# A change to a kernel

A Trainium2 kernel in raw Bass. Each change is traced through the code before it is run; then its result is given, and at the end why.

## The inputs

From the reference program:

~~~python
kernel_name = 'mk_flamingo_gated_d2_seqx_r4_99f862'
~~~

The reference program's inputs, by name, type and shape:

~~~text
x: float32 [4, 512, 512]
ctx_2048: float32 [4, 512, 512]
g_xattn: float32 [2]
g_ffn: float32 [2]
L0_ffn_w_gate: float32 [512, 8]
L0_ffn_wi_0: float32 [8, 512, 256]
L0_ffn_wi_1: float32 [8, 512, 256]
L0_ffn_wo: float32 [8, 256, 512]
L1_xattn_decay: float32 []
L1_xattn_W_in: float32 [512, 512]
L1_xattn_b_in: float32 [512]
L1_xattn_W_out: float32 [512, 512]
L1_xattn_b_out: float32 [512]
L1_xattn_gamma: float32 [512]
L1_xattn_beta: float32 [512]
L1_ffn_Wr: float32 [512, 64]
L1_ffn_router_bias: float32 [64]
L1_ffn_Wg: float32 [64, 512, 128]
L1_ffn_Wu: float32 [64, 512, 128]
L1_ffn_Wd: float32 [64, 128, 512]
L1_ffn_Sg: float32 [2, 512, 512]
L1_ffn_Su: float32 [2, 512, 512]
L1_ffn_Sd: float32 [2, 512, 512]
~~~

## The kernel

This version passes the check below. Parts that the changes do not touch are left out, as marked.

~~~python
from contextlib import ExitStack
import concourse.bass as bass
from concourse import mybir
F32 = mybir.dt.float32
F32R = mybir.dt.float32r
BF16 = mybir.dt.bfloat16
I32 = mybir.dt.int32
U32 = mybir.dt.uint32
ALU = mybir.AluOpType
ACT = mybir.ActivationFunctionType
AX = mybir.AxisListType
P = 128
B, SEQ, D = 4, 512, 512
TILES = B * SEQ // P
TPB = SEQ // P
DB = D // P
HEAD = 64
E0, M0 = 8, 256
E1, H1, TOP1, CAP1 = 64, 128, 4, 128
NSH, HSH = 2, 512
LN_EPS = 1e-5
E0_STRIDE = B * SEQ + P
L0_TILES = (B * SEQ * 2 + E0 * (P - 1)) // P
DUMMY_ROW = E0 * E0_STRIDE
TAB0_ROWS = DUMMY_ROW + E0 * P
ZERO_CHUNKS = 2 * E0
W_RING = 12
W_EARLY = 9
X_RING = 8
X_EARLY = 4
# ... lines 31 to 36 stand in the diff
        if alone:
            eng.wait_ge(sem, alone)
        eng.wait_ge(sem, value)
    elif value > 0:
        eng.wait_ge(sem, value)
# ... lines 42 to 45 left out
def valid(*tiles, n=TILES):
    return all(not isinstance(k, int) or 0 <= k < n for k in tiles)
def steps(eng, step, n, ring, lead, tail):
    first, last = max(-(-lead // ring), -(-4 // ring)), (n - lead) // ring
# ... lines 50 to 56 left out
def build(nc, A, out):
    ctx = ExitStack()
    with ctx:
        def sb(name, shape, dt=F32, c=ctx, side=None):
            return c.enter_context(nc.sbuf_tensor(name, shape, dt, side=side))
        bank = [ctx.enter_context(nc.psum_tensor(f"bank{n}", [P, 512], F32)) for n in range(8)]
        x_sb = sb("x_sb", [P, TILES, D])
        ident = sb("ident", [P, P])
        identb = sb("identb", [P, P], BF16)
        onesb = sb("onesb", [P, P], BF16)
        before = sb("before", [P, P], BF16)
        iota_e = sb("iota_e", [P, E1])
        base0 = sb("base0", [P, E0])
# ... lines 70 to 73 left out
        slot0 = sb("slot0", [P, TILES, 2], I32)
        take0 = sb("take0", [P, TILES, 2], I32)
        shared_space = ExitStack()
        summary = sb("summary", [P, B, D], F32, shared_space)
        shared_space.close()
        split_space = sb("split_space", [P, B * D], F32R)
        mstate = sb("mstate", [P, DB, B])
        tinfo = sb("tinfo", [1, L0_TILES, 2], I32)
        bin_col = sb("bin_col", [P, DB])
# ... lines 83 to 88 stand in the diff
        sums1 = nc.dram_tensor("sums1", (B * SEQ, D), F32, kind="Internal").ap()
        out_rows = out.rearrange("b t d -> (b t) d")
        out_begun = ctx.enter_context(nc.semaphore("out_begun"))
        arena0 = ExitStack()
        later = ExitStack()
        with arena0:
            w01 = sb("w01", [P, E0 * DB, 2 * M0], F32, arena0, "right")
# ... lines 96 to 101 stand in the diff
            scattered0 = [ctx.enter_context(nc.semaphore(f"scattered_{n}")) for n in ("even", "odd")]
# ... lines 103 to 105 left out
                T["zeros"] = sb("zeros", [P, XW], F32, held)
                T["chosen"] = sb("chosen", [P, 2, E0], BF16, held)
                T["ccol"] = sb("ccol", [P, 2, TPB], F32, held)
                T["ucol"] = sb("ucol", [P, DB, B], F32, held)
                T["ones"] = sb("ones", [P, E0], F32, held)
                T["win"], T["wout"] = (sb(n, [P, DB, D], F32, held) for n in ("win", "wout"))
# ... lines 112 to 135 left out
def attention(nc, A, T):
    c = ExitStack()
    with c:
        def sb(name, shape, dt=F32):
            return c.enter_context(nc.sbuf_tensor(name, shape, dt))
        def sem(name):
            return c.enter_context(nc.semaphore(name))
        x_sb, bank = T["x_sb"], T["bank"]
        ident, identb, onesb, before = T["ident"], T["identb"], T["onesb"], T["before"]
        gates, iota_e, base0, rowid = T["gates"], T["iota_e"], T["base0"], T["rowid"]
        w01, wo0, s_w0, s_zero1 = T["w01"], T["wo0"], T["s_w0"], T["s_zero1"]
        zeros, chosen = T["zeros"], T["chosen"]
# ... lines 148 to 153 left out
        attn = sb("attn", [P, D])
        numer = sb("numer", [P, D])
        xnT = sb("xnT", [P, DB, P])
# ... lines 157 to 167 left out
        mask = sb("mask", [P, 2, E0], BF16)
        rows = sb("rows", [P, E0])
        junk = sb("junk", [P, 2, E0])
        slotf = sb("slotf", [P, 2])
# ... lines 172 to 193 stand in the diff
        k_hi, k_lo, q_parts = (parts.enter_context(nc.sbuf_tensor(n, [P, 2, 2, D], F32R)) for n in ("k_hi", "k_lo", "q_parts"))
# ... lines 195 to 200 left out
        pm_full, pm_read = sem("pm_full"), sem("pm_read")
# ... lines 202 to 208 stand in the diff
        s_full, p_ready, p_used, qk_done = sem("s_full"), sem("p_ready"), sem("p_used"), sem("qk_done")
        sums_ready, po_read, x1_ready = sem("sums_ready"), sem("po_read"), sem("x1_ready")
        xnT_full, xnT_ready = sem("xnT_full"), sem("xnT_ready")
        lg_full, mask_ready, pos_full, pos_read = sem("lg_full"), sem("mask_ready"), sem("pos_full"), sem("pos_read")
        slot_ready = sem("slot_ready")
        scattered = T["scattered0"]
        pS, pO, pM, pT = bank[0:2], bank[2:6], bank[6], bank[7]
        x_v = A["x"].rearrange("b (t p) d -> p (b t) d", p=P)
        ctx_at = [T["wout"][:, n, :] for n in range(4)] + [ctx_late[:, n, :] for n in range(TILES - 4)]
        c_v = A["ctx_2048"].rearrange("b (t p) d -> p (b t) d", p=P)
        first_rough = (pM, pO[2], pO[3], pT)
        NA = 3
        SMALL = 16 * 4
# ... lines 222 to 228 stand in the diff
            at = A["ctx_2048"].rearrange("b (g h c) d -> (b g) h c d", h=2, c=HEAD)
            src = at[t] if isinstance(t, int) else at[bass.ds(t, 1)].rearrange("o h c d -> h (o c) d")
# ... lines 231 to 238 left out
        def pad(eng, experts_):
            eng.wait_ge(pad_ready, 1)
            for e in experts_:
                first = eng.value_load(padrow[0:1, e:e + 1], min_val=0, max_val=TAB0_ROWS - P)
                eng.dma_start(T["tab0"][bass.ds(first, P), :], zeros[:, 0:D]).then_inc(T["s_padded"], 16)
        @block.sync
        def _(sp):
            sp.dma_start(x_sb[:, 0:NA, :], x_v[:, 0:NA, :]).then_inc(s_xA, 16)
# ... lines 247 to 252 left out
            sp.dma_start(x_sb[:, NA:, :], x_v[:, NA:, :]).then_inc(s_xB, 16)
# ... lines 254 to 261 stand in the diff
            wo0_v = wo0[:].rearrange("p (e b) d -> p e b d", e=E0)
            def pick(t, u):
                return t[u] if isinstance(u, int) else t[bass.ds(u, 1)].rearrange("o r d -> (o r) d")
            def behind(u):
                at = [w01_v[:, u, :, 0:M0], w01_v[:, u, :, M0:2 * M0], wo0_v[:, u]] if isinstance(u, int) else [
                    x.rearrange("p o b m -> p (o b) m") for x in (
                        w01_v[:, bass.ds(u, 1), :, 0:M0], w01_v[:, bass.ds(u, 1), :, M0:2 * M0], wo0_v[:, bass.ds(u, 1)])]
                for x, name in zip(at, ("L0_ffn_wi_0", "L0_ffn_wi_1", "L0_ffn_wo")):
                    sp.dma_start(x, pick(A[name], u).rearrange("(b p) m -> p b m", p=P)).then_inc(s_w0, 16)
                for n in range(2):
                    chunk = t1[u * 2 + n] if isinstance(u, int) else \
                        t1[bass.ds(u * 2 + n, 1)].rearrange("o p r d -> p (o r) d")
                    sp.dma_start(chunk, zeros[:].unsqueeze(1).broadcast_to(
                        [P, E1 * CAP1 // (ZERO_CHUNKS * P), XW])).then_inc(s_zero1, 16)
# ... lines 276 to 282 stand in the diff
                    sp.wait_ge(k_lo_ready, t - 1)
                    load_k(sp, t, n)
                    if n == 0:
# ... lines 286 to 294 stand in the diff
            sp.wait_ge(k_lo_ready, TILES)
            load_context(0)
            sp.wait_ge(qk_done, TILES)
            for n in range(1, 4):
# ... lines 299 to 305 stand in the diff
            nc.gpsimd.memset(onesb[:], 1.0)
            nc.gpsimd.memset(zeros[:], 0.0)
            pool.drain()
# ... lines 309 to 315 stand in the diff
            nc.gpsimd.memset(power[:], -0.5)
            nc.gpsimd.iota(iota_e[:], [[1, E1]], base=0, channel_multiplier=0, allow_small_or_imprecise_dtypes=True)
            nc.gpsimd.iota(base0[:], [[E0_STRIDE, E0]], base=0, channel_multiplier=0,
                           allow_small_or_imprecise_dtypes=True)
            nc.gpsimd.iota(T["base1"][:], [[CAP1, E1]], base=0, channel_multiplier=0,
                           allow_small_or_imprecise_dtypes=True)
# ... lines 322 to 328 stand in the diff
            pool.drain()
# ... lines 330 to 344 left out
            for i in range(-3, TILES + 3):
# ... lines 346 to 351 left out
                if i == TILES + 2:
                    pool.wait_ge(pad_ready, 1)
                    for e in range(6, E0):
                        nc.gpsimd.indirect_dma_start(T["tab0"], bass.IndirectOffsetOnAxis(padrow[:, e:e + 1], 0),
                                                     zeros[:, 0:D], None).then_inc(T["s_padded_too"], 16)
                if valid(i + 2):
                    s = i % 2
                    need(pool, q_split, i + 2)
                    nc.gpsimd.tensor_scalar(q[:], x_sb[:, i + 2, :], ln1[:, s, 0:1], ln1[:, s, 1:2],
                                            ALU.mult, ALU.add).then_inc(q_ready, 1)
                if valid(i + 1):
                    low_half(i + 1, 0)
                if valid(i - 1):
                    pool.wait_ge(po_read, i)
# ... lines 366 to 375 stand in the diff
                    pool.drain()
# ... lines 377 to 396 left out
        @block.tensor
# ... lines 398 to 414 stand in the diff
                    last.then_inc(ctx_summed, 1)
            def counts():
                nc.tensor.matmul(pS[0][:, 0:E0], onesb[:], mask[:, (TILES - 1) % 2, :], start=True, stop=False)
# ... lines 418 to 423 stand in the diff
                last.then_inc(sum_full, 1)
            def context_columns():
                pe.wait_ge(urow_ready, 1)
# ... lines 427 to 432 stand in the diff
                    for part in (k_hi, k_lo):
                        last = nc.tensor.matmul(pS[h][:], part[:, s, h, sb_ * P:sb_ * P + P], q_parts[:, s, h, :],
# ... lines 435 to 455 left out
            def step(i, u, odd):
                s, o = odd, 1 - odd
# ... lines 458 to 466 stand in the diff
                        need(pe, po_read, i - 1)
                        pe.wait_ge(v_loaded[s], u * 32 + 32)
                    for h in range(2):
# ... lines 470 to 473 left out
# ... lines 474 to 486 stand in the diff
                        if b == 0:
                            need(pe, q_split, i + 2)
# ... lines 489 to 501 stand in the diff
# ... lines 502 to 504 left out
                    if b == 2 and valid(i - 2):
                        need(pe, xnT_ready, i - 1)
                        for d in range(DB):
                            last = nc.tensor.matmul(pT[:, 0:E0], xnT[:, d, :], wg[:, d, :],
# ... lines 509 to 516 stand in the diff
            nc.scalar.activation(decay[0:1, 1:2], decay[0:1, 0:1], ACT.Exp, scale=-1.0)
            nc.scalar.activation(gates[:], graw[:], ACT.Tanh).then_inc(gates_ready, 1)
            def step(i, u, odd):
                s, o = odd, 1 - odd
                for b in range(4):
# ... lines 522 to 552 left out
                    if b == 3 and valid(i - 1):
# ... lines 554 to 556 left out
# ... lines 557 to 567 stand in the diff
            def state_weights():
                dve.wait_ge(gates_ready, 1)
                nc.vector.tensor_scalar(decay[0:1, 2:3], decay[0:1, 1:2], 1.0, None, ALU.add)
# ... lines 571 to 578 stand in the diff
# ... lines 579 to 583 left out
                last.then_inc(wsel_ready, 1)
# ... lines 585 to 595 left out
            def choose(k, s):
                dve.drain()
                nc.vector.max_index(i8[:], m8[:], logits[:])
                nc.vector.tensor_copy(row(T["top0"], k), m8[:, 0:2])
                dve.drain()
                nc.vector.tensor_copy(idxf[:], i8[:, 0:2])
                dve.drain()
                for c_ in range(2):
                    nc.vector.tensor_scalar(onehot[:, c_, :], iota_e[:, 0:E0], idxf[:, c_:c_ + 1], None, ALU.is_equal)
                dve.drain()
                nc.vector.tensor_tensor(mask[:, s, :], onehot[:, 0, :], onehot[:, 1, :],
                                        ALU.add).then_inc(mask_ready, 1)
            def place(k, s):
# ... lines 609 to 617 left out
                nc.vector.tensor_copy(row(T["slot0"], k), slotf[:]).then_inc(slot_ready, 1)
            def step(i, u, odd):
                s, o = odd, 1 - odd
                if isinstance(i, int) and i == NA - 3:
# ... lines 622 to 627 stand in the diff
                        rough_max(i + 1, o, m)
                    if m < 3 and valid(i - 1):
                        dve.drain()
                        need(dve, sums_ready, i)
                        cols_ = (slice(0, D // 2), slice(D // 2, 3 * D // 4), slice(3 * D // 4, D))[m]
                        last = nc.vector.reciprocal(attn[:, cols_], attn[:, cols_])
                        if m != 1:
# ... lines 635 to 641 stand in the diff
                        nc.vector.bn_stats(bn[:, 1, :], row(x_sb, i + 3))
                    if m == 4 and cols:
                        a, z = cols[0], cols[-1] + 1
# ... lines 645 to 650 stand in the diff
                            nc.vector.bn_aggr(mv[:, n, :], bn[:, n, :])
                        dve.drain()
# ... lines 653 to 662 stand in the diff
# ... lines 663 to 666 left out
                nc.vector.tensor_copy(padrow[:], padf[:]).then_inc(pad_ready, 1)
                nc.vector.tensor_scalar(nti[:], nti[:], 7, None, ALU.logical_shift_right)
                dve.drain()
                nc.vector.tensor_copy(ntf[:], nti[:])
# ... lines 671 to 684 stand in the diff
                dve.drain()
                nc.vector.scalar_tensor_tensor(trow[:], tskip[:], float(P), trow[:], ALU.mult, ALU.add)
# ... lines 687 to 706 stand in the diff
                dve.drain()
                dve.wait_ge(s_bias, 32)
# ... lines 709 to 716 stand in the diff
        def sb(name, shape, dt=F32):
            return c.enter_context(nc.sbuf_tensor(name, shape, dt))
        def sem(name):
            return c.enter_context(nc.semaphore(name))
        bank, ident, tinfo, w01, wo0 = T["bank"], T["ident"], T["tinfo"], T["w01"], T["wo0"]
# ... lines 722 to 730 left out
# ... lines 731 to 736 stand in the diff
# ... lines 737 to 741 left out
        pX, pH, pI, pY = bank[0:2], bank[2:4], bank[4:6], bank[6:8]
        winT, ucol, mstate, bin_col = T["win"], T["ucol"], T["mstate"], T["bin_col"]
        mrow = T["wout"][0:B, 0, :]
        mrow_full, mrow_ready = sem("m_row_full"), sem("m_row_ready")
        block = c.enter_context(nc.Block(no_gpsimd_drain=True))
# ... lines 747 to 791 left out
        def _(pe):
            def step(i, u, q):
                s, o = q % 2, 1 - q % 2
                if valid(i + 1, n=N):
# ... lines 796 to 798 left out
# ... lines 799 to 804 stand in the diff
                        for part, (x, w) in enumerate(((x_hi, up_hi), (x_lo, up_hi), (x_hi, up_lo))):
# ... lines 806 to 820 left out
                if valid(i - 1, n=N):
                    need(pe, inT_ready, i)
                    need(pe, y_ready, i - 2)
                    for m in range(MB):
                        need(pe, dn_lo_ready, (i - 1) * MB + (m + 1))
                        for part, (h, w) in enumerate(((in_hi, dn_hi), (in_lo, dn_hi), (in_hi, dn_lo))):
# ... lines 827 to 841 stand in the diff
            act.wait_ge(T["s_w0"], 16 * 3 * E0)
            def first_half(i):
                need(act, half_used, i)
                e = expert(act, tinfo, i)
                nc.scalar.copy(up_hi[:, 0:HALF, :], blocks(w01, e * DB, HALF)).then_inc(up_hi_ready, 1)
                return e
            def second_half(e):
                nc.scalar.copy(up_hi[:, HALF:DB, :], blocks(w01, e * DB + HALF, HALF)).then_inc(up_hi_ready, 1)
# ... lines 850 to 875 left out
        def _(dve):
# ... lines 877 to 881 left out
            def step(i, u, q):
# ... lines 883 to 891 left out
                if valid(i + 1, n=N):
                    need(dve, x_hi_ready, i + 2)
# ... lines 894 to 902 stand in the diff
                if valid(i, n=N):
                    need(dve, g_ready, i + 1)
                    need(dve, inT_full, i - 1)
                    nc.vector.tensor_tensor(inter[:, s, :], act_g[:], pH[s][:, M0:2 * M0],
# ... lines 907 to 918 stand in the diff
def middle(nc, A, T):
    c = ExitStack()
    with c:
        def sb(name, shape, dt=F32):
            return c.enter_context(nc.sbuf_tensor(name, shape, dt))
        def sem(name):
            return c.enter_context(nc.semaphore(name))
        x_sb, bank, ident, onesb, before = T["x_sb"], T["bank"], T["ident"], T["onesb"], T["before"]
        gates, iota_e, summary = T["gates"], T["iota_e"], T["summary"]
        flat_hi, flat_lo, w_hi, w_lo = T["flat_hi"], T["flat_lo"], T["w_hi"], T["w_lo"]
        stage = T["stage_gate"][:], T["stage_up"]
        top0, take0 = T["top0"], T["take0"]
        pX, pL, pC, pG, pU = bank[0:2], bank[2], bank[3], bank[4:6], bank[6:8]
        pY = pG + pU
# ... lines 933 to 954 left out
        mask = sb("mask1", [P, TPB, E1], BF16)
        chosen = T["chosen1"]
        junk = sb("junk1", [P, TPB * TOP1, E1])
        posf = sb("posf", [P, TPB * TOP1])
        woutT, mstate = summary, T["mstate"]
# ... lines 960 to 982 left out
        lg_full, mask_ready, pos_full, pos_read = (sem(n) for n in (
            "lg1_full", "mask1_ready", "pos1_full", "pos1_read"))
# ... lines 985 to 992 left out
        block = c.enter_context(nc.Block(no_gpsimd_drain=True))
# ... lines 994 to 1134 left out
            def positions(g):
                need(pe, mask_ready, g + 1)
                need(pe, pos_read, g)
                for j in range(TPB):
                    nc.tensor.matmul(places_of(j), before[:], mask[:, j, :], start=True, stop=False)
                    for i in range(j):
                        nc.tensor.matmul(places_of(j), onesb[:], mask[:, i, :], start=False, stop=False)
                    last = nc.tensor.matmul(places_of(j), onesb[:], chosen[:], start=False, stop=True)
                last.then_inc(pos_full, 1)
# ... lines 1144 to 1293 left out
            def choose(g):
                need(dve, lg_full, g * TPB + TPB)
                nc.vector.tensor_tensor(logits[:], pL[:, 0:TPB * E1].rearrange("p (j e) -> p j e", j=TPB),
                                        bias_r[:].unsqueeze(1).broadcast_to([P, TPB, E1]), ALU.add)
                dve.drain()
                for j in range(TPB):
                    nc.vector.max(m8[:, j, :], logits[:, j, :])
                dve.drain()
                for j in range(TPB):
                    nc.vector.max_index(i8[:, j, :], m8[:, j, :], logits[:, j, :])
                nc.vector.tensor_tensor(wt1[:], m8[:, :, 0:TOP1], m8[:, :, 0:1].broadcast_to([P, TPB, TOP1]),
                                        ALU.subtract).then_inc(less_max, 1)
                dve.drain()
# ... lines 1307 to 1610 left out
def experts(nc, A, T):
    c = ExitStack()
    with c:
        def sb(name, shape, dt=F32):
            return c.enter_context(nc.sbuf_tensor(name, shape, dt))
        def sem(name):
            return c.enter_context(nc.semaphore(name))
        bank, ident = T["bank"], T["ident"]
        x_sb, hidden, w_sd = T["x_sb"], T["hidden"], T["w_sd"]
        RING = 8
        loaded = T["s_w1"]
        slots = [expert_slot(T, n) for n in range(W_RING)]
# ... lines 1623 to 1638 left out
        added = [sem(f"m1_added_{n}") for n in range(SUMS)]
        xT_full, xT_ready, h_full, g_ready, h_ready = (sem(n) for n in (
            "m1_xT_full", "m1_xT_ready", "m1_h_full", "m1_g_ready", "m1_h_ready"))
        y_full, y_ready = sem("m1_y_full"), sem("m1_y_ready")
        down_hi_ready, down_lo_ready = sem("m1_down_hi_ready"), sem("m1_down_lo_ready")
        back_full, back_read = sem("shared_back_full"), sem("shared_back_read")
        pX, pH, pY, pB = bank[0:2], bank[2:4], bank[4:6], bank[6:8]
        CHUNKS = SharedExperts.CHUNKS
        BACK = 4
        LATE = TPB - AT_ONCE
        late_hidden, FIRST_LATE = T["late_hidden"], (B - 2) * TPB + AT_ONCE
        JOIN = BACK + LATE * CHUNKS + 5
# ... lines 1651 to 1657 stand in the diff
# ... lines 1658 to 1680 left out
        def _(pool):
            pool.wait_ge(T["out_begun"], 16 * B)
            for e in range(E1):
                if e == JOIN:
                    pool.wait_ge(back_read, LATE)
                    pool.wait_ge(added[e % SUMS], entries(e) - 16)
                    nc.gpsimd.dma_start(T["out_rows"].rearrange("(t p) d -> p t d", p=P)[:, FIRST_LATE:FIRST_LATE + LATE, :],
                                        x_sb[:, FIRST_LATE:FIRST_LATE + LATE, :],
                                        accum_op=ALU.add).then_inc(added[e % SUMS], 16)
                if e >= SUMS:
                    pool.wait_ge(added[e % SUMS], entries(e))
                pool.wait_ge(y_ready, e + 1)
                nc.gpsimd.indirect_dma_start(
                    tables[e % SUMS], bass.IndirectOffsetOnAxis(token[:, e % META:e % META + 1], 0), y[:, e % RING, :], None,
                    bounds_check=B * SEQ - 1, oob_is_err=False, compute_op=ALU.add).then_inc(added[e % SUMS], 16)
            for s in range(SUMS):
# ... lines 1697 to 1707 stand in the diff
                s, o = i % 2, 1 - i % 2
# ... lines 1709 to 1757 left out
        def _(dve):
            for i in range(E1 + 1):
# ... lines 1760 to 1778 left out
                if i >= 1:
                    dve.wait_ge(y_full, i)
                    if i > RING:
                        dve.wait_ge(added[(i - 1 - RING) % SUMS], entries(i - 1 - RING + SUMS))
                    m = (i - 1) % META
                    nc.vector.tensor_scalar(y[:, (i - 1) % RING, :], pY[o][:], weight[:, m:m + 1], None,
                                            ALU.mult).then_inc(y_ready, 1)
                if back_at(i - 1) and back_at(i - 1)[1] == CHUNKS - 1:
# ... lines 1787 to 1790 left out
# ... lines 1791 to 1797 stand in the diff
        self.nc, self.T = nc, T
        n = self.CHUNKS
        self.g = c.enter_context(nc.sbuf_tensor(f"sh_gate_{tag}", [P, 2, SEQ], F32))
        self.up_full, self.g_ready, self.h_ready, self.y_full, self.y_read = (
            c.enter_context(nc.semaphore(f"sh_{s}_{tag}")) for s in ("up_full", "g_ready", "h_ready", "y_full", "y_read"))
    def up(self, pe, c, n, gate, up, cols, fresh, split=None):
        nc, T = self.nc, self.T
# ... lines 1805 to 1845 left out
def kernel(**inputs):
# ... lines 1847 to 1852 left out
    for name in INPUTS:
# ... lines 1854 to 1857 left out
        A[name] = nc.dram_tensor(f"in_{name}", a.shape, mybir.dt.from_np(a.dtype), kind="ExternalInput").ap()
    for name in ("W_in", "W_out"):
        a = np.ascontiguousarray(arrays[f"in_L1_xattn_{name}"].T)
        arrays[f"in_{name}_turned"] = a
        A[f"{name}_turned"] = nc.dram_tensor(f"in_{name}_turned", a.shape, F32, kind="ExternalInput").ap()
    turned = arrays["in_ctx_2048"].reshape(TILES, 2, HEAD, TPB, P).transpose(0, 4, 1, 3, 2)
    arrays["in_ctx_by_column"] = np.ascontiguousarray(turned)
    A["ctx_by_column"] = nc.dram_tensor("in_ctx_by_column", turned.shape, F32, kind="ExternalInput").ap()
# ... lines 1866 to 1869 left out
~~~

## The check

Each version is built for the chip and then run in the instruction-level simulator with its race detector on. The run must end, and the outputs must be finite and agree with the reference within bounds. A version can fail by a data race, a semaphore race, a deadlock, NaN or inf, wrong values, a read of memory that it has not written, or a refusal by the build. The simulator fills memory that was never written with NaN and refuses most reads of bytes that still belong to an earlier tile.

## Change 1, to the kernel above

~~~diff
--- before.py
+++ after.py
@@ -31,6 +31,7 @@
 XW = D + 16
 NO_TOKEN = 1 << 20
 SUMS = 2
+EARLY_ROWS = 1
 AT_ONCE = 1
 def need(eng, sem, value, alone=0):
     if not isinstance(value, int):
@@ -83,6 +84,8 @@
         power1 = sb("power", [P, TPB])
         tokens1 = sb("tokens", [P, TILES], I32)
         chosen1 = sb("chosen1", [P, E1], BF16)
+        ntf0 = sb("ntf", [P, E0])
+        padrow0 = sb("padrow", [P, E0], I32)
         tab0 = nc.dram_tensor("tab0", (TAB0_ROWS, D), F32, kind="Internal").ap()
         ytab0 = nc.dram_tensor("ytab0", (L0_TILES * P, D), F32, kind="Internal").ap()
         tab1 = nc.dram_tensor("tab1", (E1 * CAP1, XW), F32, kind="Internal").ap()
@@ -96,6 +99,7 @@
             wo0 = sb("wo0", [P, E0 * (M0 // P), D], F32, arena0, "right")
             s_w0 = arena0.enter_context(nc.semaphore("weights0_loaded"))
             s_padded = ctx.enter_context(nc.semaphore("table0_padded"))
+            ucol_ready = ctx.enter_context(nc.semaphore("ucol_ready"))
             s_padded_too = ctx.enter_context(nc.semaphore("table0_padded_too"))
             s_zero1 = ctx.enter_context(nc.semaphore("table1_zeroed"))
             s_win = ctx.enter_context(nc.semaphore("w_in_loaded"))
@@ -172,22 +176,19 @@
         wg = sb("wg", [P, DB, E0])
         graw = sb("graw", [P, 4])
         ccol, ucol, ones = T["ccol"], T["ucol"], T["ones"]
-        flip = xnT[:, 0, :]
+        flip = sb("flip", [P, P])
         decay = sb("decay", [1, 4])
         kdec = sb("kdec", [1, 1])
         invt = sb("invt", [1, 1])
-        crow = attn[0:1, :]
+        crow = sb("crow", [1, SEQ])
         wsel = sb("wsel", [P, B, TPB, B])
         urow = sb("urow", [B, D])
-        padf, padrow = sb("padf", [P, E0]), sb("padrow", [P, E0], I32)
-        cnt, ntf, nti = sb("cnt", [P, E0]), sb("ntf", [P, E0]), sb("nti", [P, E0], I32)
+        padf, padrow = sb("padf", [P, E0]), T["padrow0"]
+        cnt, ntf, nti = sb("cnt", [P, E0]), T["ntf0"], sb("nti", [P, E0], I32)
         cum = sb("cum", [1, E0])
         texp, tskip, trow = (sb(n, [1, L0_TILES]) for n in ("texp", "tskip", "trow"))
         csum = sb("csum", [P, 1])
-        usum = sb("usum", [P, 4 * TILES])
-        big = sb("big", [P, L0_TILES * E0])
-        past = big[0:1, 0:L0_TILES * E0].rearrange("p (t e) -> p t e", e=E0)
-        slots = usum[:, 2 * TILES:4 * TILES]
+        past = sb("past", [1, L0_TILES, E0])
         iota_i = iota_e[0:1, 0:L0_TILES]
         bin_col, woutT = T["bin_col"], T["summary"]
         parts = ExitStack()
@@ -202,7 +203,7 @@
         k_hi_ready, k_lo_ready, q_ready = sem("k_hi_ready"), sem("k_lo_ready"), sem("q_ready")
         q_hi_ready, q_split, recip_ready = sem("q_hi_ready"), sem("q_split"), sem("recip_ready")
         var_ready, ln2_ready, xn_ready = sem("var_ready"), sem("ln2_ready"), sem("xn_ready")
-        ctx_loaded = [sem(f"ctx_loaded_{n}") for n in range(2)]
+        ctx_loaded = [sem(f"ctx_loaded_{n}") for n in range(TILES // 4)]
         ctx_summed, ln_done = sem("ctx_summed"), sem("ln_done")
         cnt_full, pad_ready, sum_full = sem("cnt_full"), sem("pad_ready"), sem("weights_sum_full")
         s_bias = sem("summary_bias_loaded")
@@ -222,7 +223,7 @@
         crow_ready, col_full, col_ready = sem("crow_ready"), sem("col_full"), sem("col_ready")
         wsel_ready = sem("wsel_ready")
         urow_ready, uT_full = sem("urow_ready"), sem("uT_full")
-        block = c.enter_context(nc.Block())
+        block = c.enter_context(nc.Block(no_gpsimd_drain=True))
         def rough_bank(k, m):
             return first_rough[m % len(first_rough)] if isinstance(k, int) and k == 0 else pM
         def load_k(eng, t, slot):
@@ -254,8 +255,6 @@
             for t in range(2):
                 load_v(sp, t, t)
             sp.wait_ge(consts_ready, 1)
-            sp.dma_start(T["tab0"][DUMMY_ROW:, :].rearrange("(r p) d -> p r d", p=P),
-                         zeros[:, 0:D].unsqueeze(1).broadcast_to([P, E0, D])).then_inc(s_zero1, 16)
             t1 = T["tab1"].rearrange("(n r p) d -> n p r d", p=P, n=ZERO_CHUNKS)
             sums = T["sums1"].rearrange("(n r p) d -> n p r d", p=P, n=E0)
             w01_v = w01[:].rearrange("p (e b) m -> p e b m", e=E0)
@@ -276,7 +275,6 @@
                 chunk = sums[u] if isinstance(u, int) else sums[bass.ds(u, 1)].rearrange("o p r d -> p (o r) d")
                 sp.dma_start(chunk, zeros[:, 0:D].unsqueeze(1).broadcast_to(
                     [P, B * SEQ // (E0 * P), D])).then_inc(s_zero1, 16)
-            behind(0)
             with sp.Fori(1, TILES // 2) as u:
                 for n in range(2):
                     t = u * 2 + n
@@ -286,9 +284,12 @@
                         behind(u)
                     sp.wait_ge(p_used, u * 16 + (n * 8 - 8))
                     load_v(sp, t, n)
+            behind(0)
+            sp.dma_start(T["tab0"][DUMMY_ROW:, :].rearrange("(r p) d -> p r d", p=P),
+                         zeros[:, 0:D].unsqueeze(1).broadcast_to([P, E0, D])).then_inc(s_zero1, 16)
             def load_context(n):
                 for t in range(4 * n, 4 * n + 4):
-                    sp.dma_start(ctx_at[t], c_v[:, t, :]).then_inc(ctx_loaded[min(n, 1)], 16)
+                    sp.dma_start(ctx_at[t], c_v[:, t, :]).then_inc(ctx_loaded[n], 16)
             sp.dma_start(woutT[:], A["W_out_turned"].rearrange("(b p) d -> p b d", p=P)).then_inc(s_bias, 16)
             sp.dma_start(bin_col[:], A["L1_xattn_b_in"].rearrange("(b p) -> p b", p=P),
                          allow_slow_non_contiguous=True).then_inc(s_bias, 16)
@@ -299,7 +300,7 @@
                 load_context(n)
             sp.wait_ge(p_used, 8 * TILES)
             sp.dma_start(T["win"][:], A["W_in_turned"].rearrange("(b p) d -> p b d", p=P)).then_inc(T["s_win"], 16)
-            pad(sp, range(0, 4))
+            pad(sp, range(0, 3))
         @block.gpsimd
         def _(pool):
             nc.gpsimd.memset(ident[:], 0.0)
@@ -309,7 +310,7 @@
             nc.gpsimd.iota(zeros[:, D:D + 1].bitcast(I32), [[0, 1]], base=NO_TOKEN, channel_multiplier=1)
             nc.gpsimd.memset(vT[:, :, :, 1, :], 1.0)
             nc.gpsimd.memset(chosen[:], 0.0)
-            nc.gpsimd.memset(flip, 0.0)
+            nc.gpsimd.memset(flip[:], 0.0)
             nc.gpsimd.memset(ones[:], 1.0)
             nc.gpsimd.memset(invt[:], 1.0 / SEQ)
             nc.gpsimd.memset(wsel[:], 0.0)
@@ -322,7 +323,7 @@
             nc.gpsimd.iota(rowid[:], [[0, 1]], base=0, channel_multiplier=1, allow_small_or_imprecise_dtypes=True)
             pool.drain()
             nc.gpsimd.affine_select(ident[:], ident[:], [[-1, P]], ALU.not_equal, 1.0, base=0, channel_multiplier=1)
-            nc.gpsimd.affine_select(flip, flip, [[1, P]], ALU.not_equal, 1.0, base=1 - P, channel_multiplier=1)
+            nc.gpsimd.affine_select(flip[:], flip[:], [[1, P]], ALU.not_equal, 1.0, base=1 - P, channel_multiplier=1)
             nc.gpsimd.affine_select(before[:], onesb[:], [[1, P]], ALU.is_ge, 0.0, base=-1, channel_multiplier=-1)
             pool.drain()
             nc.gpsimd.tensor_copy(identb[:], ident[:])
@@ -366,10 +367,13 @@
                     for n in range(2):
                         cols_ = slice(n * D // 2, (n + 1) * D // 2)
                         pool.wait_ge(recip_ready, 2 * i + n - 1)
-                        nc.gpsimd.tensor_tensor(attn[:, cols_], attn[:, cols_], numer[:, cols_], ALU.mult)
-                    pool.drain()
-                    nc.gpsimd.tensor_tensor(x_sb[:, i - 1, :], x_sb[:, i - 1, :], attn[:],
-                                            ALU.add).then_inc(x1_ready, 1)
+                        last = nc.gpsimd.tensor_tensor(attn[:, cols_], attn[:, cols_], numer[:, cols_], ALU.mult)
+                    if i == TILES:
+                        last.then_inc(x1_ready, 1)
+                    else:
+                        pool.drain()
+                        nc.gpsimd.tensor_tensor(x_sb[:, i - 1, :], x_sb[:, i - 1, :], attn[:],
+                                                ALU.add).then_inc(x1_ready, 1)
                 if valid(i + 1):
                     low_half(i + 1, 1)
                 if valid(i + 2) and i < 0:
@@ -398,17 +402,18 @@
         def _(pe):
             pe.wait_ge(consts_ready, 1)
             pe.wait_ge(s_small, SMALL)
-            pe.wait_ge(crow_ready, 1)
-            for j in range(TPB):
-                last = nc.tensor.matmul(pM[:, j:j + 1], crow[0:1, j * P:j * P + P], ones[0:1, 0:1], start=True, stop=True)
-            last.then_inc(col_full, 1)
-            pe.wait_ge(col_ready, 1)
-            nc.tensor.matmul(pM[:, 0:TPB], flip, ccol[:, 0, :], start=True, stop=True).then_inc(col_full, 1)
-            pe.wait_ge(wsel_ready, 1)
+            def decay_column():
+                pe.wait_ge(crow_ready, 1)
+                for j in range(TPB):
+                    last = nc.tensor.matmul(pM[:, j:j + 1], crow[0:1, j * P:j * P + P], ones[0:1, 0:1], start=True, stop=True)
+                last.then_inc(col_full, 1)
+            def turned_column():
+                pe.wait_ge(col_ready, 1)
+                nc.tensor.matmul(pM[:, 0:TPB], flip[:], ccol[:, 0, :], start=True, stop=True).then_inc(col_full, 1)
             def weighted_context(tiles):
                 for t in tiles:
-                    if t in (0, 4):
-                        pe.wait_ge(ctx_loaded[t // 4], 16 * (TILES - 4) if t else 64)
+                    if t % 4 == 0:
+                        pe.wait_ge(ctx_loaded[t // 4], 64)
                     last = nc.tensor.matmul(pM[0:B, :], wsel[:, t // TPB, t % TPB, :], ctx_at[t],
                                             start=(t == 0), stop=(t == TILES - 1))
                 if t == TILES - 1:
@@ -418,6 +423,7 @@
                 nc.tensor.matmul(pS[0][:, 0:E0], onesb[:], chosen[:, (TILES - 1) % 2, :], start=False,
                                  stop=True).then_inc(cnt_full, 1)
             def weights_sum():
+                pe.wait_ge(wsel_ready, 1)
                 for j in range(TPB):
                     last = nc.tensor.matmul(pS[1][:, 0:1], ccol[:, 1, j:j + 1].broadcast_to([P, P]), ones[:, 0:1],
                                             start=(j == 0), stop=(j == TPB - 1))
@@ -427,6 +433,16 @@
                 for n in range(DB):
                     last = nc.tensor.transpose(pM[:, n * B:n * B + B], urow[:, n * P:n * P + P], ident[0:B, 0:B])
                 last.then_inc(uT_full, 1)
+            def first_projections():
+                pe.wait_ge(T["s_win"], 16)
+                pe.wait_ge(T["ucol_ready"], 1)
+                for n in range(EARLY_ROWS):
+                    nc.tensor.matmul(T["bank"][6][0:B, :], ucol[:, n, :], T["win"][:, n, :], start=(n == 0), stop=False)
+            def positions(i, o):
+                need(pe, mask_ready, i - 2)
+                nc.tensor.matmul(pT[:, 0:E0], before[:], mask[:, o, :], start=True, stop=False)
+                nc.tensor.matmul(pT[:, 0:E0], onesb[:], chosen[:, o, :], start=False,
+                                 stop=True).then_inc(pos_full, 1)
             def scores(i, s, sb_):
                 for h in range(2):
                     need(pe, p_ready, i * 8 + (sb_ * 2 + h - 1))
@@ -458,9 +474,16 @@
                 if valid(i):
                     need(pe, q_split, i + 1)
                     need(pe, k_lo_ready, i + 1)
+                late = isinstance(i, int) and i >= TILES
                 for b in range(4):
                     if valid(i):
                         scores(i, s, b)
+                    if late and b == 0 and valid(i - 3):
+                        positions(i, o)
+                    if isinstance(i, int) and (i, b) == (TILES - 1, 1):
+                        decay_column()
+                    if isinstance(i, int) and (i, b) == (TILES - 1, 3):
+                        turned_column()
                     if b > 0 and valid(i + 1):
                         rough(i + 1, o, (None, 1, 3, 5)[b])
                     if b == 1 and valid(i):
@@ -474,13 +497,8 @@
                         if b == 3 and h == 0 and valid(i + 1):
                             rough(i + 1, o, 6)
                     if b == 0 and valid(i - 3):
-                        need(pe, mask_ready, i - 2)
-                        nc.tensor.matmul(pT[:, 0:E0], before[:], mask[:, o, :], start=True, stop=False)
-                        nc.tensor.matmul(pT[:, 0:E0], onesb[:], chosen[:, o, :], start=False,
-                                         stop=True).then_inc(pos_full, 1)
-                        if isinstance(i, int) and i == TILES + 1:
-                            weights_sum()
-                            weighted_context(range(6, 9))
+                        if not late:
+                            positions(i, o)
                         if isinstance(i, int) and i == TILES + 2:
                             counts()
                     if valid(i + 1):
@@ -489,13 +507,14 @@
                             need(pe, k_hi_ready, i + 2)
                         rough(i + 1, o, (0, 2, 4, 7)[b])
                     if isinstance(i, int) and (i, b) == (TILES, 1):
+                        weights_sum()
                         weighted_context(range(0, 2))
                     if isinstance(i, int) and (i, b) == (TILES, 3):
-                        weighted_context(range(2, 6))
+                        weighted_context(range(2, 9))
                     if isinstance(i, int) and (i, b) == (TILES + 1, 1):
                         weighted_context(range(9, 10))
                     if isinstance(i, int) and (i, b) == (TILES + 1, 3):
-                        weighted_context(range(10, 13))
+                        weighted_context(range(10, 12))
                     if b == 0 and valid(i - 2):
                         need(pe, pos_read, i - 2)
                         need(pe, xn_ready, i - 1)
@@ -509,8 +528,9 @@
                                                     start=(d == 0), stop=(d == DB - 1))
                         last.then_inc(lg_full, 1)
             steps(pe, step, TILES, 2, 2, 3)
-            weighted_context(range(13, TILES))
+            weighted_context(range(12, TILES))
             context_columns()
+            first_projections()
         @block.scalar
         def _(act):
             act.wait_ge(s_small, SMALL)
@@ -557,11 +577,13 @@
                         nc.scalar.activation(xn[:, o, :], row(x_sb, i - 1), ACT.Identity,
                                              scale=ln2[:, o, 0:1], bias=ln2[:, o, 1:2]).then_inc(xn_ready, 1)
             steps(act, step, TILES, 2, 2, 2)
-            pad(act, range(4, 6))
+            pad(act, range(3, 4))
             act.wait_ge(ctx_summed, 1)
             nc.scalar.copy(urow[:], pM[0:B, :]).then_inc(urow_ready, 1)
+            pad(act, range(4, 5))
             act.wait_ge(uT_full, 1)
-            nc.scalar.copy(ucol[:].rearrange("p n b -> p (n b)"), pM[:, 0:DB * B])
+            nc.scalar.copy(ucol[:].rearrange("p n b -> p (n b)"), pM[:, 0:DB * B]).then_inc(T["ucol_ready"], 1)
+            pad(act, range(5, 6))
         @block.vector
         def _(dve):
             dve.wait_ge(consts_ready, 1)
@@ -571,8 +593,9 @@
                 dve.drain()
                 nc.vector.reciprocal(kdec[:], decay[0:1, 2:3])
                 dve.drain()
-                nc.vector.tensor_tensor_scan(crow, kdec[:].broadcast_to([1, SEQ]), invt[:].broadcast_to([1, SEQ]),
+                nc.vector.tensor_tensor_scan(crow[:], kdec[:].broadcast_to([1, SEQ]), invt[:].broadcast_to([1, SEQ]),
                                              0.0, ALU.mult, ALU.add).then_inc(crow_ready, 1)
+            def decay_columns():
                 dve.wait_ge(col_full, 1)
                 nc.vector.tensor_copy(ccol[:, 0, :], pM[:, 0:TPB]).then_inc(col_ready, 1)
                 dve.wait_ge(col_full, 2)
@@ -622,6 +645,8 @@
                     dve.wait_ge(s_xB, 16)
                 cols = [n for n, k in enumerate((i - 1, i + 3)) if valid(k)]
                 for m in range(8):
+                    if m == 0 and isinstance(i, int) and i == TILES + 2:
+                        summed_bias()
                     if m == 0 and valid(i - 3):
                         place(i - 3, o)
                     if valid(i + 1):
@@ -635,7 +660,6 @@
                             last.then_inc(recip_ready, 1)
                     if m == 2 and isinstance(i, int) and i == TILES:
                         largest(i - 2)
-                        choose(i - 2, s)
                     if m == 3 and valid(i + 3):
                         if isinstance(i, int):
                             dve.wait_ge(s_xA, 16)
@@ -645,6 +669,9 @@
                         need(dve, ln_done, i + 3)
                         if valid(i - 1):
                             need(dve, x1_ready, i, alone=1)
+                            if isinstance(i, int) and i == TILES:
+                                nc.vector.tensor_tensor(x_sb[:, i - 1, :], x_sb[:, i - 1, :], attn[:], ALU.add)
+                                dve.drain()
                             nc.vector.bn_stats(bn[:, 0, :], row(x_sb, i - 1))
                         dve.drain()
                         for n in cols:
@@ -653,10 +680,12 @@
                         nc.vector.tensor_scalar(ve[:, a:z], mv[:, a:z, 1], LN_EPS, None, ALU.add).then_inc(var_ready, 1)
                     if m == 5 and valid(i - 2) and not (isinstance(i, int) and i == TILES):
                         largest(i - 2)
-                    if m == 7 and valid(i - 2) and not (isinstance(i, int) and i == TILES):
+                    if m == 7 and valid(i - 2):
                         choose(i - 2, s)
-                if isinstance(i, int) and i == -3:
+                if isinstance(i, int) and i == TILES - 2:
                     state_weights()
+                if isinstance(i, int) and i == TILES - 1:
+                    decay_columns()
             def tiles_of_experts():
                 dve.wait_ge(cnt_full, 1)
                 nc.vector.tensor_copy(cnt[:], pS[0][:, 0:E0])
@@ -671,14 +700,14 @@
                 dve.drain()
                 nc.vector.tensor_tensor_scan(cum[:], ones[0:1, 0:E0], ntf[0:1, :], 0.0, ALU.mult, ALU.add)
                 dve.drain()
-                nc.vector.tensor_tensor(past, iota_i.unsqueeze(2).broadcast_to([1, L0_TILES, E0]),
+                nc.vector.tensor_tensor(past[:], iota_i.unsqueeze(2).broadcast_to([1, L0_TILES, E0]),
                                         cum[:].unsqueeze(1).broadcast_to([1, L0_TILES, E0]), ALU.is_ge)
                 dve.drain()
-                nc.vector.tensor_reduce(texp[:], past, AX.X, ALU.add)
-                dve.drain()
-                nc.vector.tensor_tensor(past, past, ntf[0:1, :].unsqueeze(1).broadcast_to([1, L0_TILES, E0]), ALU.mult)
-                dve.drain()
-                nc.vector.tensor_reduce(tskip[:], past, AX.X, ALU.add)
+                nc.vector.tensor_reduce(texp[:], past[:], AX.X, ALU.add)
+                dve.drain()
+                nc.vector.tensor_tensor(past[:], past[:], ntf[0:1, :].unsqueeze(1).broadcast_to([1, L0_TILES, E0]), ALU.mult)
+                dve.drain()
+                nc.vector.tensor_reduce(tskip[:], past[:], AX.X, ALU.add)
                 nc.vector.tensor_scalar(trow[:], texp[:], float(E0_STRIDE), None, ALU.mult)
                 dve.drain()
                 nc.vector.tensor_tensor(tskip[:], iota_i, tskip[:], ALU.subtract)
@@ -687,20 +716,6 @@
                 dve.drain()
                 nc.vector.tensor_copy(T["tinfo"][0:1, :, 0], trow[:])
                 nc.vector.tensor_scalar(T["tinfo"][0:1, :, 1], texp[:], float(E0 - 1), None, ALU.min)
-            def rows_of_results():
-                ge = big[:, 0:2 * TILES * (E0 - 1)].rearrange("p (t e) -> p t e", e=E0 - 1)
-                shape = [P, 2 * TILES, E0 - 1]
-                nc.vector.tensor_copy(slots, T["slot0"][:].rearrange("p t k -> p (t k)"))
-                nc.vector.tensor_scalar(ntf[:], ntf[:], float(P), float(-E0_STRIDE), ALU.mult, ALU.add)
-                dve.drain()
-                nc.vector.tensor_tensor(ge, slots.unsqueeze(2).broadcast_to(shape),
-                                        base0[:, 1:E0].unsqueeze(1).broadcast_to(shape), ALU.is_ge)
-                dve.drain()
-                nc.vector.tensor_tensor(ge, ge, ntf[:, 0:E0 - 1].unsqueeze(1).broadcast_to(shape), ALU.mult)
-                dve.drain()
-                nc.vector.tensor_reduce(usum[:, 0:2 * TILES], ge, AX.X, ALU.add)
-                dve.drain()
-                nc.vector.tensor_tensor(T["take0"][:].rearrange("p t k -> p (t k)"), slots, usum[:, 0:2 * TILES], ALU.add)
             def summed_bias():
                 dve.wait_ge(sum_full, 1)
                 nc.vector.tensor_copy(csum[:], pS[1][:, 0:1])
@@ -709,8 +724,6 @@
                 nc.vector.tensor_scalar(bin_col[:], bin_col[:], csum[:, 0:1], None, ALU.mult)
             steps(dve, step, TILES, 2, 3, 3)
             tiles_of_experts()
-            rows_of_results()
-            summed_bias()
 def mixture0(nc, A, T):
     c = ExitStack()
     with c:
@@ -731,6 +744,9 @@
         inter = sb("m0_inter", [P, 2, M0])
         in_hi, in_lo = (sb(f"m0_interT_{n}", [P, 2, MB, P], F32R) for n in ("hi", "lo"))
         y = sb("m0_y", [P, 2, D])
+        ge, slots, usum = (sb(f"m0_{n}", [P] + s) for n, s in (
+            ("past", [2 * TILES, E0 - 1]), ("slots", [2 * TILES]), ("passed", [2 * TILES])))
+        ntf, base0 = T["ntf0"], T["base0"]
         x_loaded = [sem(f"m0_x_loaded_{n}") for n in range(RING)]
         stored = [sem("m0_stored_even"), sem("m0_stored_odd")]
         xT_full, x_hi_ready, x_lo_ready = sem("xT_full"), sem("x_hi_ready"), sem("x_lo_ready")
@@ -799,6 +815,9 @@
                     for d in range(DB):
                         last = nc.tensor.transpose(pX[o][:, d * P:d * P + P], xb[:, n, d * P:d * P + P], ident[:])
                     last.then_inc(xT_full, 1)
+                if isinstance(i, int) and i == -1:
+                    nc.tensor.matmul(pY[0][0:B, :], ucol[:, DB - 1, :], winT[:, DB - 1, :], start=False,
+                                     stop=True).then_inc(mrow_full, 1)
                 def up(half):
                     need(pe, up_lo_ready, 2 * i + (half + 1))
                     for d in range(half * HALF, half * HALF + HALF):
@@ -827,15 +846,13 @@
                             last = nc.tensor.matmul(pY[o][:], h[:, o, m, :], w[:, m, :], start=(m == 0 and part == 0),
                                                     stop=(m == MB - 1 and part == 2))
                         last.then_inc(y_full if m == MB - 1 else dn_used, 1)
-                if isinstance(i, int) and i == -1:
+                if isinstance(i, int) and i == 0:
                     pe.wait_ge(mrow_ready, 1)
                     for n in range(DB):
                         last = nc.tensor.transpose(pY[1][:, n * B:n * B + B], mrow[:, n * P:n * P + P], ident[0:B, 0:B])
                     last.then_inc(mrow_full, 1)
-            pe.wait_ge(T["s_win"], 16)
-            for n in range(DB):
-                last = nc.tensor.matmul(pY[0][0:B, :], ucol[:, n, :], winT[:, n, :], start=(n == 0), stop=(n == DB - 1))
-            last.then_inc(mrow_full, 1)
+            for n in range(EARLY_ROWS, DB - 1):
+                nc.tensor.matmul(pY[0][0:B, :], ucol[:, n, :], winT[:, n, :], start=False, stop=False)
             steps(pe, step, N, RING, 1, 1)
         @block.scalar
         def _(act):
@@ -894,9 +911,8 @@
                     nc.vector.tensor_tensor(x_lo[:, o].rearrange("p d t -> p (d t)"), pX[o][:],
                                             x_hi[:, o].rearrange("p d t -> p (d t)"), ALU.subtract).then_inc(x_lo_ready, 1)
                 if isinstance(i, int) and i == -1:
-                    dve.wait_ge(mrow_full, 2)
-                    nc.vector.tensor_tensor(mstate[:], pY[1][:, 0:DB * B].rearrange("p (n b) -> p n b", b=B),
-                                            bin_col[:].unsqueeze(2).broadcast_to([P, DB, B]), ALU.add)
+                    dve.wait_ge(mrow_full, 1)
+                    nc.vector.tensor_copy(mrow, pY[0][0:B, :]).then_inc(mrow_ready, 1)
                 if valid(i + 1, n=N) and valid(i, n=N):
                     e = expert(dve, tinfo, i + 1)
                     split_up(i + 1, e, 0)
@@ -907,12 +923,28 @@
                                             ALU.mult).then_inc(in_ready, 1)
                 if valid(i + 1, n=N) and valid(i, n=N):
                     split_up(i + 1, e, 1)
+                if isinstance(i, int) and i == 0:
+                    dve.wait_ge(mrow_full, 2)
+                    nc.vector.tensor_tensor(mstate[:], pY[1][:, 0:DB * B].rearrange("p (n b) -> p n b", b=B),
+                                            bin_col[:].unsqueeze(2).broadcast_to([P, DB, B]), ALU.add)
+            def rows_of_results():
+                shape = [P, 2 * TILES, E0 - 1]
+                nc.vector.tensor_copy(slots[:], T["slot0"][:].rearrange("p t k -> p (t k)"))
+                nc.vector.tensor_scalar(ntf[:], ntf[:], float(P), float(-E0_STRIDE), ALU.mult, ALU.add)
+                dve.drain()
+                nc.vector.tensor_tensor(ge[:], slots[:].unsqueeze(2).broadcast_to(shape),
+                                        base0[:, 1:E0].unsqueeze(1).broadcast_to(shape), ALU.is_ge)
+                dve.drain()
+                nc.vector.tensor_tensor(ge[:], ge[:], ntf[:, 0:E0 - 1].unsqueeze(1).broadcast_to(shape), ALU.mult)
+                dve.drain()
+                nc.vector.tensor_reduce(usum[:], ge[:], AX.X, ALU.add)
+                dve.drain()
+                nc.vector.tensor_tensor(T["take0"][:].rearrange("p t k -> p (t k)"), slots[:], usum[:], ALU.add)
             e0 = expert(dve, tinfo, 0)
             for half in range(2):
                 split_up(0, e0, half)
-            dve.wait_ge(mrow_full, 1)
-            nc.vector.tensor_copy(mrow, pY[0][0:B, :]).then_inc(mrow_ready, 1)
             steps(dve, step, N, RING, 1, 1)
+            rows_of_results()
 def expert(eng, tinfo, i):
     at = tinfo[0:1, i, 1:2] if isinstance(i, int) else tinfo[0:1, bass.ds(i, 1), 1:2].rearrange("p o d -> p (o d)")
     return eng.value_load(at, min_val=0, max_val=E0 - 1)
@@ -1651,7 +1683,7 @@
         PARTS = 4
         tables = T["sums1"], T["out_rows"]
         rest = T["summary"]
-        rest_loaded, rest_ready, stored = sem("rest_loaded"), sem("rest_ready"), sem("out_stored")
+        rest_loaded, joined = sem("rest_loaded"), added[0]
         block = c.enter_context(nc.Block(no_gpsimd_drain=True))
         def back_at(i):
             return divmod(i - BACK, CHUNKS) if 0 <= i - BACK < (LATE + TPB) * CHUNKS else None
@@ -1697,11 +1729,11 @@
                 pool.wait_ge(added[s], entries(E1 + s))
             whole, part = (t.rearrange("(n p r) d -> n p (r d)", n=PARTS, p=P) for t in (T["out_rows"], T["sums1"]))
             for n in range(PARTS - 1):
-                nc.gpsimd.dma_start(whole[n], part[n], max_dma_last_dim=2 * 4 * D, accum_op=ALU.add).then_inc(stored, 16)
-            pool.wait_ge(rest_ready, 1)
+                nc.gpsimd.dma_start(whole[n], part[n], max_dma_last_dim=2 * 4 * D, accum_op=ALU.add).then_inc(joined, 16)
+            pool.wait_ge(back_read, LATE + TPB + 1)
             nc.gpsimd.dma_start(T["out_rows"].rearrange("(t p) d -> p t d", p=P)[:, TILES - TPB:, :], rest[:],
-                                accum_op=ALU.add).then_inc(stored, 16)
-            pool.wait_ge(stored, 16 * PARTS)
+                                accum_op=ALU.add).then_inc(joined, 16)
+            pool.wait_ge(joined, 16 * E1 // SUMS + 16 * PARTS)
         @block.tensor
         def _(pe):
             for i in range(-1, E1 + 1):
@@ -1791,7 +1823,7 @@
                     nc.vector.tensor_scalar(x_sb[:, FIRST_LATE + j, :], pB[j % 2][:], T["gates"][:, 3:4], None,
                                             ALU.mult).then_inc(back_read, 1)
             dve.wait_ge(rest_loaded, 16)
-            nc.vector.tensor_tensor(rest[:], rest[:], x_sb[:, TILES - TPB:, :], ALU.add).then_inc(rest_ready, 1)
+            nc.vector.tensor_tensor(rest[:], rest[:], x_sb[:, TILES - TPB:, :], ALU.add).then_inc(back_read, 1)
 class SharedExperts:
     CHUNKS = NSH * HSH // P
     def __init__(self, nc, T, c, tag):
~~~

### Trace

1. Hunks in order.
- `EARLY_ROWS = 1`. `ntf0` and `padrow0` become outer buffers and `ucol_ready` an outer semaphore.
- `flip` and `crow` get their own storage. `usum` and `big` go, and `past` is a `[1, 39, 8]` tile.
- `ctx_loaded` grows from two semaphores to four.
- The attention block takes `no_gpsimd_drain=True`.
- On SP, the dummy-row zeroing and `behind(0)` move after the Fori. Pads are now SP 0-2, ACT 3, 4, 5, Pool 6-7.
- Pool leaves the residual add of tile 15 to DVE.
- On PE, the decay columns move to step 15, `weights_sum` to (16,1), late `positions` ahead in b=0, and the context ranges are recut. `first_projections` writes bank 6.
- On DVE, `choose(14)` moves to m=7, `state_weights` to the end of step 14, `decay_columns` to the end of step 15, and `summed_bias` to step 18.
- In mixture0, `rows_of_results` moves in and the mrow chain shifts.
- In experts, `stored` becomes `added[0]` and `rest_ready` becomes a count of `back_read`.

2. Are the new step tests met by Python integers? `steps` gives DVE lead 3: last = (16-3)//2 = 6, so dynamic steps are 4..11 and 14, 15, 16, 18 are static. PE has lead 2: last = 7, so 14 onward is static. All the new equality tests can fire.

3. Does PE overwrite pM in (15,1) while DVE still reads rough scores? The last `rough_max(i + 1, ...)` is in DVE step 14. `state_weights()` follows it in that step and ends in `.then_inc(crow_ready, 1)`, which `decay_column` waits for. The drains in between finish the reads.

4. Can `turned_column` at (15,3) deadlock? It waits for `col_ready`, which DVE gives after all of step 15. DVE step 15 needs the logits of tile 13 (PE (15,2), earlier) and tile 14's sums and x1_ready, both of which rest on tile 14's output. None of these is behind (15,3). DVE then waits for `col_full` 2, which PE gives right after `col_ready`. `wsel_ready` follows, and `weights_sum` at (16,1) waits for it before pM is reused by `weighted_context`. No cycle arises.

5. Does `weights_sum` at (16,1) hit pS[1] under ACT's exp? Tile 15's last P·V product must have consumed the last P block before step 16 b=1, and its `p_ready` comes from ACT after it read pS. The PV lines are partly left out, but `scores` uses the same counter. DVE reads pS[1] at step 18 while `counts` writes pS[0], another bank.

6. Context ranges are 0-1, 2-8, 9, 10-11, 12-15: every tile once. Each semaphore receives 4·16 = 64, and PE waits for 64 at t = 0, 4, 8, 12. This is sound even though DMAs finish out of order.

7. Late `positions`: at PE step 16, `mask_ready` ≥ 14 comes from DVE step 15 m=7. At step 17, ≥ 15 comes from `choose(14)`, now at step 16 m=7. DVE step 16 before that needs lg_full 15 (PE (16,2)) and x1_ready 16 (Pool), neither behind PE step 17. pT's old logits were read before that mask. m8 and logits are not rewritten between m=2 and m=7.

8. Tile 15 residual: Pool increments `x1_ready` on its second half product. Each Q7 core runs its share in order, so completion of the second implies the first. DVE waits for 16, adds attn into x_sb, drains, then runs `bn_stats`. Nothing refills attn afterwards. ACT normalises only after statistics that follow this add. Both operands and the output are SBUF.

9. `state_weights` no longer borrows attn, which would be live at step 14; `crow` has its own tile. The same holds for `flip` against xnT, and Pool sets `flip` before `consts_ready`.

10. Bank 6 chain: the uT transposes go to pM, ACT copies them and increments `ucol_ready`, PE waits, then n=0 with start=True clears the bits. Mixture0 adds n=1, 2, then n=3 in step -1 with stop=True. In between, PE transposes only into pX (banks 0, 1). `s_win` was waited for on PE. Rows 0..3 are each added once, so the accumulation is whole.

11. mrow handshake: DVE step -1 waits for mrow_full 1 (PE step -1) and increments mrow_ready. PE step 0 waits for it and transposes into bank 7. DVE's end of step 0 waits for 2. Is bank 7 overwritten first? Tile 1's y goes there at PE step 2, behind `inT_ready` 2, which needs DVE's product of step 1, after bank 7 is read. Bank 6's first y is at PE step 1, after mrow_ready. PE's end of step 0 needs nothing behind DVE's wait.

12. `rows_of_results` reads `ntf0`, `base0` and `slot0`, all outer storage, on the DVE that wrote ntf and slot0. Each dependent pair is separated by a drain. take0 is written before the mixture block closes.

13. Without Pool's drain, which Pool work can outlive attention? The indirect pads read `padrow`, now outer, and `zeros`, in `held`. Scatters read slot0 (outer) and probably xn, which is attention-local; the lines around the scatters and mixture0's waits are left out. A semaphore wait, not the issuing order, is what covers a DMA, as the Trainium skill's page on DMA says. No printed line shows xn overwritten early. This stays the main residue.

14. Moving `behind(0)` and the dummy zeroing keeps the s_w0 and s_zero1 totals. The printed ACT wait is the full `16 * 3 * E0`. Pads to s_padded remain six. Pads 3, 4 and 5 on ACT wait for `pad_ready`, which depends only on counts at PE (18,0), so context copying is not in a loop with it.

15. Experts: LATE = 3, CHUNKS = 8, JOIN = 4+24+5 = 33, which is odd, so its extra 16 goes to added[1]. added[0] gets 32·16 = 512, equal to `16 * E1 // SUMS`, and the four final DMAs bring 576. `back_read`: the printed write covers j = 0..6, seven increments, and the final DVE add makes 8 = LATE + TPB + 1. Earlier waits on added[0] ask for less, and DVE's precede the new increments through Pool's y_ready chain.

16. Space: attention gains flip 512, crow 2048 and loses usum 256; past replaces big at 1248. Mixture0 gains 896 + 128 + 128, plus 64 outer bytes. The total cannot be formed, and growth is about 2 KiB.

17. The printed waits close each moved access. The riskiest is the reuse of pM for the decay columns in mid-pipeline, closed by `pe.wait_ge(crow_ready, 1)` and `pe.wait_ge(wsel_ready, 1)`. What remains is the dropped Pool drain (a race) and the space. The forecast is a pass.

Verdict before the run: it passes the check (chance of passing: 77 in 100).

### Result

The version passed the check. It also gave the right result on a Trainium2 chip.

## Why change 1 passed

A near version failed with a data race:

~~~text
RaceCondition: Single-core race (core 0)
READ(summary) without proper synchronization with prior op WRITE(summary) that updates rest_loaded to 16, but this READ only waited on rest_loaded >= 0. Both are SDMA packets (numbered per (queue, engine) ring, over the whole run, in the order their producers registered them): prior is packets on HWDGE queue of SP (qSPDynamicHW) engines 0,1,2,3,4,5,6,7,8,9,10,11,12,13,14,15 (#522 on engine 0); current is packets on SWDGE queue 0 (qPoolDynamic) engines 0,1,2,3,4,5,6,7,8,9,10,11,12,13,14,15 (#198 on engine 0): different DMA queues, and nothing but a waited semaphore orders packets across queues. [cut]
[cut]
~~~

From that version to this one:

~~~diff
--- before.py
+++ after.py
@@ -1731,5 +1731,5 @@
             for n in range(PARTS - 1):
                 nc.gpsimd.dma_start(whole[n], part[n], max_dma_last_dim=2 * 4 * D, accum_op=ALU.add).then_inc(joined, 16)
-            pool.wait_ge(back_read, TPB + 1)
+            pool.wait_ge(back_read, LATE + TPB + 1)
             nc.gpsimd.dma_start(T["out_rows"].rearrange("(t p) d -> p t d", p=P)[:, TILES - TPB:, :], rest[:],
                                 accum_op=ALU.add).then_inc(joined, 16)
~~~

The closest place is the last accumulate from `rest`, the `summary` buffer, in `experts`. Pool never waits on `rest_loaded`. In the printed lines only DVE does, with `dve.wait_ge(rest_loaded, 16)`, before it adds into `rest` and increments `back_read`. Pool must therefore wait for that particular increment, which is the last one.

`LATE` is 4 - 1 = 3 and `TPB` is 4, so DVE's copies out of `pB` give 3 + 4 = 7 increments and the add gives the eighth. `pool.wait_ge(back_read, LATE + TPB + 1)` asks for 8, so the load of `rest` and the add are both complete before the DMA reads.

The near version asked for `TPB + 1` = 5, which copies alone can meet. The message shows the result: the SWDGE packets read `summary` having "only waited on rest_loaded >= 0", against SP's load that brings `rest_loaded` to 16. At 5 nothing covers DVE's add either; the message as printed names only the load.

The deciding rule is in the message, "nothing but a waited semaphore orders packets across queues", and the Trainium skill's page on DMA agrees. The count comes from the code.

The trace in hindsight. Step 15 decided it: seven copies and DVE's add make 8. It did not say that the eighth increment also carries the wait on `rest_loaded`.

Step 14 is false in "`pad_ready`, which depends only on counts at PE (18,0)": DVE step 18 first runs `summed_bias()`, which waits for `sum_full` and for `s_bias` at 32, and `place(15, ...)`. `weights_sum` sits at PE (16,1) and the bias loads precede the pads on SP, so there is still no cycle.

Steps 2, 5 and 13 rested partly on left-out lines; "probably xn" in step 13 was a guess. The pass settles for the simulator the dropped Pool drain and, for the build, the space of step 16. The right chip result does not prove every ordering.

To carry over. When two semaphores are merged into one counted semaphore, count every increment from every source and check that the wait can be met only after the one that stands for the needed event, including the DMA wait it carries.
